# A change to a kernel

A Trainium2 kernel in raw Bass. Each change is traced through the code before it is run; then its result is given, and at the end why.

## The inputs

From the reference program:

~~~python
kernel_name = 'mk_flamingo_gated_d2_seqx_r8_4e25d2'
~~~

The reference program's inputs, by name, type and shape:

~~~text
x: float32 [64, 64, 128]
ctx_1024: float32 [64, 64, 128]
mask_BxSxS2_ff0: float32 [64, 64, 64]
g_xattn: float32 [2]
g_ffn: float32 [2]
L0_xattn_Wq: float32 [128, 128]
L0_xattn_bq: float32 [128]
L0_xattn_Wk: float32 [128, 128]
L0_xattn_bk: float32 [128]
L0_xattn_Wv: float32 [128, 128]
L0_xattn_bv: float32 [128]
L0_xattn_Wo: float32 [128, 128]
L0_xattn_bo: float32 [128]
L0_xattn_P: float32 [16, 16]
L0_ffn_router_w: float32 [8, 128]
L0_ffn_w1: float32 [8, 512, 128]
L0_ffn_w2: float32 [8, 128, 512]
L0_ffn_expert_scale: float32 [8]
L1_xattn_ln_g: float32 [128]
L1_xattn_ln_b: float32 [128]
L1_xattn_cln_g: float32 [128]
L1_xattn_cln_b: float32 [128]
L1_xattn_Wq: float32 [128, 1024]
L1_xattn_Wkv: float32 [128, 128]
L1_xattn_Wout: float32 [1024, 128]
L1_xattn_W1: float32 [128, 1024]
L1_xattn_W2: float32 [512, 128]
L1_ffn_w1: float32 [8, 128, 352]
L1_ffn_w3: float32 [8, 128, 352]
L1_ffn_w2: float32 [8, 352, 128]
~~~

## The kernel

This version passes the check below. Parts that the changes do not touch are left out, as marked.

~~~python
from contextlib import ExitStack
import concourse.bass as bass
from concourse import mybir
F32 = mybir.dt.float32
ALU = mybir.AluOpType
ACT = mybir.ActivationFunctionType
AX = mybir.AxisListType
D = 128
SEQ = 64
NSEQ = 64
TOK = 128
T = NSEQ * SEQ // TOK
H = 16
HP = H // 2
HD0 = D // H
HD1 = 64
E0 = 8
F0 = 512
FC0 = F0 // 128
REG = NSEQ * SEQ + 128
NS = (2 * NSEQ * SEQ + E0 * 127) // 128 + 1
SPARE = NS - 2 * NSEQ * SEQ // 128
ROWS = E0 * REG + SPARE * 128
GT = 4
G = T // GT
E1 = 8
F1 = 352
F1C = [(0, 128), (128, 128), (256, 96)]
CT = SEQ // E1
MLP = 512
# ... lines 31 to 36 stand in the diff
def known(n):
    return isinstance(n, int)
def after(eng, sem, n):
    if not known(n) or n > 0:
        eng.wait_ge(sem, n)
def live(t, n=T):
    return not known(t) or 0 <= t < n
def pipelined(eng, step, lead, trail, n=T, lo=4):
    hi = n - lead - (n - lead) % 2
    for s in range(-lead, lo):
        step(s, s % 2)
    with eng.Fori(0, (hi - lo) // 2) as i:
        for u in range(2):
            step(i * 2 + (lo + u), u)
    for s in range(hi, n + trail):
        step(s, s % 2)
def build(nc, x, ctx_in, mask, g_xattn, g_ffn, wqT0, bq0, wkT0, bk0, wvT0, bv0, woT0, bo0, P0,
          routerT, w1T0, w2T0, escale, ln_g, ln_b, cln_g, cln_b, wq1, wkv1, wout1, w1m, w2m,
          w1e, w3e, w2e, shape_consts, out, y_rows, o_rows):
    with ExitStack() as ctx:
        def sb(name, *shape, dtype=F32):
            return ctx.enter_context(nc.sbuf_tensor(name, [128, *shape], dtype))
        def sem(name):
            return ctx.enter_context(nc.semaphore(name))
# ... lines 61 to 68 left out
        wq0_sb = sb("wq0_sb", D)
# ... lines 70 to 74 left out
        Pc = sb("Pc", H)
# ... lines 76 to 82 left out
        wout_sb = sb("wout_sb", HP, D)
# ... lines 84 to 112 left out
        def part(which, *shape):
# ... lines 114 to 116 left out
            lo = at.get(which, 0)
            at[which] = lo + n
            assert at[which] <= SIZES[which], (which, at)
            a = arenas[which][:, lo:lo + n]
# ... lines 121 to 126 left out
        xcT = [part("ac", 4, 128) for _ in range(2)]
        qT = [part("ac", TOK) for _ in range(2)]
        kT = [part("ac", TOK) for _ in range(2)]
        KE = [part("ac", H, TOK) for _ in range(2)]
        VB = [part("ac", 2, HP, VW) for _ in range(2)]
        Ea = [part("ac", H, SEQ) for _ in range(2)]
        ETa = [part("ac", HP, TOK) for _ in range(2)]
        On = [part("ac", H, HD0) for _ in range(2)]
        OTa = [part("ac", TOK) for _ in range(2)]
        stat = [part("ac", 16) for _ in range(2)]
# ... lines 137 to 153 left out
        before = part("bd", E0, E0)
# ... lines 155 to 174 left out
        QT = [part("ac", HP, TOK) for _ in range(2)]
# ... lines 176 to 178 left out
        ETc = [part("ac", HP, TOK) for _ in range(2)]
        OTc = [part("ac", HP, TOK) for _ in range(2)]
# ... lines 181 to 184 left out
        csum = [part("ac", H) for _ in range(2)]
        cinv = [part("ac", H) for _ in range(2)]
        at["bd"] = 0
        zn = [part("bd", D) for _ in range(2)]
        dst_ = [part("bd", 16) for _ in range(2)]
        ZT = part("bd", T * TOK)
        Td = [part("bd", 512) for _ in range(2)]
        Ud = [part("bd", 512) for _ in range(3)]
        at["ac"] = 0
        RT = part("ac", T * TOK)
        PS = ctx.enter_context(nc.psum_tensor("PS", [128, 8, 512], F32))
        small_loaded = sem("small_loaded")
        x_loaded = [sem(f"x_loaded{i}") for i in range(4)]
        w0_loaded = sem("w0_loaded")
        ctx_loaded = [sem(f"ctx_loaded{u}") for u in range(2)]
        w1l_loaded = sem("w1l_loaded")
        wd_loaded = sem("wd_loaded")
        ident_zero = sem("ident_zero")
        ident_ready = sem("ident_ready")
        half_ready = sem("half_ready")
        gates_ready = sem("gates_ready")
# ... lines 206 to 213 stand in the diff
        y_n = sem("y_n"); y_tin = sem("y_tin"); y_t = sem("y_t"); r_logits = sem("r_logits"); r_rank = sem("r_rank"); r_max = sem("r_max"); r_slot = sem("r_slot")
        r_shift = sem("r_shift"); r_exp = sem("r_exp"); r_two = sem("r_two"); r_count = sem("r_count"); r_counted = sem("r_counted"); r_pos = sem("r_pos")
        yst_ready = sem("yst_ready"); ix_ready = sem("ix_ready"); pad_ix = sem("pad_ix")
        scattered = [sem(f"scattered{u}") for u in range(2)]
        padded = [sem(f"padded{e}") for e in range(E0)]; trash_zero = sem("trash_zero"); zeros_ready = sem("zeros_ready")
        consts_loaded = sem("consts_loaded"); route_const = sem("route_const")
        m_link = sem("m_link"); map_ready = sem("map_ready"); w_link = sem("w_link"); w_dif = sem("w_dif"); w_exp = sem("w_exp")
        st_loaded = [sem(f"st_loaded{u}") for u in range(2)]
        o_stored = [sem(f"o_stored{u}") for u in range(2)]
        b_ty = sem("b_ty"); b_yT = sem("b_yT"); b_h = sem("b_h"); b_t = sem("b_t"); b_u = sem("b_u"); b_tu = sem("b_tu"); b_uT = sem("b_uT")
        b_y = sem("b_y"); b_o = sem("b_o")
        g_ix = sem("g_ix"); g_sum = sem("g_sum"); g_add = sem("g_add")
        gathered = [sem(f"gathered{u}") for u in range(2)]
        c_ch = sem("c_ch"); c_ch2 = sem("c_ch2"); c_add = sem("c_add"); c_mv = sem("c_mv"); c_eps = sem("c_eps"); c_rstd = sem("c_rstd"); c_xn = sem("c_xn"); c_tin = sem("c_tin"); c_xc = sem("c_xc")
        c_kv = sem("c_kv"); c_kve = sem("c_kve"); c_q = sem("c_q"); c_qe = sem("c_qe"); c_s = sem("c_s"); c_mx = sem("c_mx")
        c_sub = sem("c_sub"); c_exp = sem("c_exp"); c_sum = sem("c_sum"); c_inv = sem("c_inv"); c_nrm = sem("c_nrm"); c_te = sem("c_te"); c_et = sem("c_et")
        c_o = sem("c_o"); c_ot = sem("c_ot"); c_h = sem("c_h"); c_t = sem("c_t"); c_g = sem("c_g"); c_u = sem("c_u"); c_out = sem("c_out"); c_res = sem("c_res")
        kb_zero = sem("kb_zero")
        d_st = sem("d_st"); d_mv = sem("d_mv"); d_eps = sem("d_eps"); d_rstd = sem("d_rstd"); d_zn = sem("d_zn"); d_tz = sem("d_tz"); d_zt = sem("d_zt")
        d_h = sem("d_h"); d_t = sem("d_t"); d_g = sem("d_g"); d_u = sem("d_u"); d_yu = sem("d_yu"); d_r = sem("d_r"); d_tr = sem("d_tr"); d_x = sem("d_x")
# ... lines 234 to 241 left out
        def _(sp):
            def load_x(i):
                sl = slice(i * LC, (i + 1) * LC)
                sp.dma_start(X[:, sl, :], x_t[:, sl, :]).then_inc(x_loaded[i], 16)
            load_x(0)
            smalls = ((wq0_sb[:, :], wqT0), (wk0_sb[:, :], wkT0), (wv0_sb[:, :], wvT0), (wo0_sb[:, :], woT0),
# ... lines 248 to 256 left out
                      (wkv_sb[:, :], wkv1), (Pc[:, :], P0), (w2m_sb[:, :, :], w2m.rearrange("(c p) d -> p c d", p=128)))
# ... lines 258 to 265 left out
            load_ctx(0, 0, a_tin, 0)
            load_ctx(1, 1, a_tin, 0)
# ... lines 268 to 271 left out
            with sp.Fori(1, T // 2) as i:
                for u in range(2):
                    load_ctx(i * 2 + u, u, a_tin, i * 2 + (u - 1))
# ... lines 275 to 282 left out
            def load_slot(i, u):
                if live(i, NS):
                    after(sp, b_ty, i - 1)
                    if known(i) and i < E0:
# ... lines 287 to 300 left out
            pipelined(sp, step_b, 3, 2, n=NS, lo=6)
            load_ctx(0, 0, a_tin, T)
            load_ctx(1, 1, a_tin, T)
# ... lines 304 to 312 left out
        def _(pool):
# ... lines 314 to 328 left out
            def rstd(t, u):
                if live(t):
                    pool.wait_ge(a_mv, t + 1)
                    pool.tensor_tensor(stat[u][:, 8:9], stat[u][:, 7:8], eps[:, 0:1], ALU.add).then_inc(a_eps, 1)
                    pool.wait_ge(a_eps, t + 1)
                    pool.tensor_tensor(stat[u][:, 9:10], stat[u][:, 8:9], minus_half[:, 0:1], ALU.pow).then_inc(a_rstd, 1)
            def scale_k(t, u):
                if live(t):
                    pool.wait_ge(a_k, t + 1)
                    pool.tensor_tensor(KE[u][:, HP:H, :], kT[u].unsqueeze(1).to_broadcast([128, HP, TOK]),
                                       Pc[:, HP:H].unsqueeze(2).to_broadcast([128, HP, TOK]), ALU.mult).then_inc(a_kep, 1)
            def add_bias(t):
                if live(t):
                    pool.wait_ge(a_xn, t + 1)
                    pool.tensor_tensor(X[:, bass.ts(t, 1), :].squeeze(1), X[:, bass.ts(t, 1), :].squeeze(1), gbo[:, :], ALU.add).then_inc(a_xb, 1)
            def rstd_y(t, u):
                if live(t):
                    pool.wait_ge(y_mv, t + 1)
                    pool.tensor_tensor(ystat[u][:, 8:9], ystat[u][:, 7:8], eps[:, 0:1], ALU.add).then_inc(y_eps, 1)
                    pool.wait_ge(y_eps, t + 1)
                    pool.tensor_tensor(ystat[u][:, 7:8], ystat[u][:, 8:9], minus_half[:, 0:1], ALU.pow).then_inc(y_rstd, 1)
                    pool.wait_ge(y_rstd, t + 1)
                    pool.tensor_copy(MR[:, bass.ts(t, 1), :].squeeze(1), ystat[u][:, 6:8]).then_inc(y_saved, 1)
            def scatter(t, u):
                if live(t):
                    pool.wait_ge(r_pos, t + 1)
                    after(pool, scattered[u], t * 16 - 16 * u)
                    pool.tensor_copy(ixs[u][:, :], POS[:, bass.ts(t, 1), :].squeeze(1)).then_inc(ix_ready, 1)
                    pool.wait_ge(ix_ready, t + 1)
                    pool.wait_ge(yst_ready, t + 1)
                    pool.tensor_tensor(pool_spare[:, :], eps[:, 0:1], eps[:, 0:1], ALU.add)
# ... lines 360 to 371 stand in the diff
            def rstd_c(t, u, k):
                if live(t):
                    pool.wait_ge(c_mv, t * 2 + (k + 1))
                    a = 12 if k == 0 else 28
                    n = 2 if k == 0 else 1
                    pool.tensor_tensor(cst[u][:, a + 4:a + 4 + n], cst[u][:, a + 1:a + 2 * n:2], eps[:, 0:n], ALU.add).then_inc(c_eps, 1)
                    pool.wait_ge(c_eps, t * 2 + (k + 1))
                    pool.tensor_tensor(cst[u][:, a + 6:a + 6 + n], cst[u][:, a + 4:a + 4 + n], minus_half[:, 0:n], ALU.pow).then_inc(c_rstd, 1)
            def divide(t, u):
                if live(t):
                    pool.wait_ge(c_inv, t + 1)
                    pool.tensor_tensor(Ec[u], Ec[u], cinv[u].unsqueeze(2).to_broadcast([128, H, SEQ]), ALU.mult).then_inc(c_nrm, 1)
            def gather(t, u):
                if live(t):
                    after(pool, gathered[u], t * 16 - 16 * u)
                    pool.tensor_copy(ixs[u][:, :], POS[:, bass.ts(t, 1), :].squeeze(1)).then_inc(g_ix, 1)
                    pool.wait_ge(g_ix, t + 1)
                    after(pool, g_sum, t - 1)
                    pool.tensor_tensor(pool_spare[:, :], eps[:, 0:1], eps[:, 0:1], ALU.add)
                    for r in range(2):
# ... lines 392 to 401 left out
            pipelined(pool, step_c, 4, 0)
# ... lines 403 to 407 left out
            with pool.Fori(0, T // 2) as i:
                for u in range(2):
                    rstd_d(i * 2 + u, u)
        @block.scalar
        def _(act):
            act.wait_ge(small_loaded, 16 * N_SMALL)
            act.activation(gates[:, :], rawg[:, :], ACT.Tanh).then_inc(gates_ready, 1)
            act.wait_ge(const_ready, 1)
            def out_t_copy(t, u):
                if live(t):
                    act.wait_ge(a_to, t + 1)
                    act.activation(OTa[u], PS[:, 7, 0:128], ACT.Identity, bias=bias0[:, 2:3]).then_inc(a_ot, 1)
            def in_copy(t, u):
                if live(t):
                    act.wait_ge(a_tin, t + 1)
                    after(act, a_qkv, t - 1)
                    act.copy(xcT[u][:, 0:2, :], PS[:, 0, 0:256].rearrange("p (a b) -> p a b", a=2)).then_inc(a_xc, 1)
                    act.copy(xcT[u][:, 2:4, :].rearrange("p b (k m) -> p b k m", k=2),
                             PS[:, 0, 128:256].rearrange("p (b m) -> p b m", b=2).unsqueeze(2).to_broadcast([128, 2, 2, SEQ])).then_inc(a_xc, 1)
            def e_t_copy(t, u):
# ... lines 428 to 440 stand in the diff
                    for k in range(2):
                        act.copy(vb[64 * k:64 * k + 64, :, :, k, 0:HD0], v[64 * k:64 * k + 64, :, :, k, :]).then_inc(a_v, 1)
            def exps(t, u):
                if live(t):
                    act.wait_ge(a_sub, t + 1)
                    act.activation(Ea[u], Ea[u], ACT.Exp).then_inc(a_exp, 1)
            def y_copy(t, u):
                if live(t):
                    act.wait_ge(y_tin, t + 1)
                    after(act, r_logits, t - 1)
                    act.copy(yt[u], PS[:, 0, 256:384]).then_inc(y_t, 1)
            def router_exp(t):
                if live(t):
                    act.wait_ge(r_shift, t + 2)
# ... lines 455 to 470 stand in the diff
                if live(i, NS):
                    act.wait_ge(b_h, i + 1)
                    after(act, b_u, i - 1)
                    act.activation(Th[u], PS[:, 1 + u, :], ACT.Tanh, scale=0.5).then_inc(b_t, 1)
            def u_t_copy(i, u):
                if live(i, NS):
                    act.wait_ge(b_tu, i + 1)
                    after(act, b_y, i - 1)
                    act.copy(UT[u], PS[:, 3 + u, :].rearrange("p (c t) -> p c t", c=FC0)).then_inc(b_uT, 1)
            def step_b(s, u):
                tanh_b(s, u)
                u_t_copy(s - 1, 1 - u)
            act.wait_ge(w_link, W_LINKS)
            pipelined(act, step_b, 0, 1, n=NS)
            def in_copy_c(t, u):
                if live(t):
                    act.wait_ge(c_tin, t + 1)
                    after(act, c_h, t - 1)
                    act.activation(xcT2[u][:, 0, :], PS[:, 0, 0:128], ACT.Identity, bias=lnv[:, 1:2], scale=lnv[:, 0:1]).then_inc(c_xc, 1)
                    act.activation(xcT2[u][:, 1, :], PS[:, 0, 128:256], ACT.Identity, bias=lnv[:, 3:4], scale=lnv[:, 2:3]).then_inc(c_xc, 1)
                    act.activation(xcT2[u][:, 2:4, :].rearrange("p b (k m) -> p b k m", k=2),
                                   PS[:, 0, 128:256].rearrange("p (b m) -> p b m", b=2).unsqueeze(2).to_broadcast([128, 2, 2, SEQ]),
                                   ACT.Identity, bias=lnv[:, 3:4], scale=lnv[:, 2:3]).then_inc(c_xc, 1)
# ... lines 494 to 513 left out
            def tanh_c(t, u):
                if live(t):
                    act.wait_ge(c_h, t + 1)
                    act.activation(tg[u], PS[:, 3, :].rearrange("p (a b) -> p a b", a=MC), ACT.Tanh, scale=0.5).then_inc(c_t, 1)
            def o_t_copy(t, u):
                if live(t):
                    act.wait_ge(c_o, t + 1)
                    act.copy(OTc[u].rearrange("p t (b l) -> p b t l", b=2),
                             PS[:, 6:8, :].rearrange("p b (t l) -> p b t l", t=HP)).then_inc(c_ot, 1)
# ... lines 523 to 531 left out
            pipelined(act, step_c, 1, 1)
# ... lines 533 to 538 left out
            for j in range(E1 * 3):
# ... lines 540 to 542 left out
                act.activation(Td[j % 2][0:n, :], PS[0:n, 2 * (j % 2), :], ACT.Tanh, scale=0.5).then_inc(d_t, 1)
        @block.vector
        def _(dve):
            for p in range(2):
                dve.memset(VB[p], 0.0).then_inc(vb_zero, 1)
            dve.wait_ge(vb_zero, 2)
            for p in range(2):
                dve.memset(VB[p][0:64, :, :, HD0:HD0 + 1], 1.0).then_inc(vb_zero, 1)
                dve.memset(VB[p][64:128, :, :, VW - 1:VW], 1.0).then_inc(vb_zero, 1)
            dve.wait_ge(small_loaded, 16 * N_SMALL)
            dve.tensor_scalar(bk_scaled[:, :], bias0[:, 1:2], HD0 ** -0.5, None, ALU.mult).then_inc(const_ready, 1)
            dve.wait_ge(gates_ready, 1)
            dve.tensor_scalar(gbo[:, :], gbo[:, :], gates[:, 0:1], None, ALU.mult).then_inc(const_ready, 1)
            dve.tensor_scalar(w2m_sb[:, :, :], w2m_sb[:, :, :], 0.5, None, ALU.mult).then_inc(const_ready, 1)
            dve.tensor_scalar(escale_sb[:, :], escale_sb[:, :], gates[:, 2:3], 0.5, ALU.mult, ALU.mult).then_inc(const_ready, 1)
            dve.tensor_scalar(gates[:, 3:4], gates[:, 3:4], 0.5, None, ALU.mult).then_inc(const_ready, 1)
            dve.wait_ge(consts_loaded, 32)
            dve.tensor_copy(before_bf[:, :], wide[:, 0:128]).then_inc(route_const, 1)
            dve.memset(ones_bf[:, :], 1.0).then_inc(route_const, 1)
            dve.tensor_copy(rows_used[:, :], consts[:, 0:E0]).then_inc(route_const, 1)
            dve.wait_ge(const_ready, 5)
            dve.wait_ge(route_const, 3)
            dve.wait_ge(ident_ready, 2)
            def xtile(t):
# ... lines 567 to 573 stand in the diff
                    dve.memset(spare[:, 1:2], 0.0)
                    dve.bn_stats(ystat[u][:, 0:6], xtile(ty)).then_inc(y_st, 1)
# ... lines 576 to 582 stand in the diff
                    dve.bn_aggr(ystat[u][:, 6:8], ystat[u][:, 0:6]).then_inc(y_mv, 1)
            def normalise_y(t, u):
                if live(t):
                    dve.wait_ge(y_rstd, t + 1)
                    after(dve, y_tin, t - 1)
                    dve.tensor_scalar(yn[u], xtile(t), ystat[u][:, 6:7], ystat[u][:, 7:8], ALU.subtract, ALU.mult).then_inc(y_n, 1)
            def rows_for_scatter(t, u):
                if live(t):
                    dve.wait_ge(y_saved, t + 1)
                    after(dve, scattered[u], t * 16 - 16 * u)
                    dve.tensor_scalar(yst[u], xtile(t), MR[:, bass.ts(t, 1), 0:1].squeeze(1), MR[:, bass.ts(t, 1), 1:2].squeeze(1),
                                      ALU.subtract, ALU.mult).then_inc(yst_ready, 1)
            v3 = [128, 2, E0]
            v4 = [128, 2, E0, E0]
            def pair(buf, t):
                return buf[:, bass.ds(t, 2), :]
            def ranked(t, k):
                dve.wait_ge(r_rank, t * LINKS + 2 * k)
            def route(t, k):
                if not live(t):
                    return
# ... lines 604 to 640 left out
                if k == 11:
                    dve.wait_ge(r_slot, t * 3 + 2)
                    dve.tensor_tensor(rows_used[:, :], rows_used[:, :], PS[:, 6, 288:296], ALU.add).then_inc(r_counted, 2)
                    for r in range(2):
                        dve.scalar_tensor_tensor(picked[:, :, r, :], pair(RK, t), float(r), slot, ALU.is_equal, ALU.mult).then_inc(r_slot, 2)
                if k == 12:
                    dve.wait_ge(r_slot, t * 3 + 6)
                    dve.reduce_sum(pair(POS, t), picked, AX.X).then_inc(r_pos, 2)
            def normalise(t, u):
                if live(t):
                    dve.wait_ge(a_rstd, t + 1)
                    after(dve, a_tin, t - 1)
                    dve.tensor_scalar(xn[u], xtile(t), stat[u][:, 6:7], stat[u][:, 9:10], ALU.subtract, ALU.mult).then_inc(a_xn, 1)
            def softmax(t, u):
                if live(t):
                    S = PS[:, 2:4, :].rearrange("p a (g m) -> p (a g) m", g=8)
                    dve.wait_ge(a_s, t + 1)
                    dve.reduce_max(mx[u], S, AX.X).then_inc(a_mx, 1)
                    dve.wait_ge(a_mx, t + 1)
                    after(dve, a_te, t - 1)
                    dve.tensor_tensor(Ea[u], S, mx[u].unsqueeze(2).to_broadcast([128, H, SEQ]), ALU.subtract).then_inc(a_sub, 1)
# ... lines 662 to 668 stand in the diff
                if live(t):
                    O = PS[:, 6, 0:HP * VW].rearrange("p (g d) -> p g d", g=H)
                    dve.wait_ge(a_av, t + 1)
                    dve.reciprocal(rs[u], O[:, :, HD0]).then_inc(a_rc, 1)
                    dve.wait_ge(a_rc, t + 1)
                    after(dve, a_to, t - 1)
                    dve.tensor_tensor(On[u], O[:, :, 0:HD0], rs[u].unsqueeze(2).to_broadcast([128, H, HD0]), ALU.mult).then_inc(a_on, 1)
            def residual(t):
                if live(t):
                    dve.wait_ge(a_pr, t + 1)
# ... lines 679 to 720 stand in the diff
                dve.memset(VC[p], 0.0).then_inc(kb_zero, 1)
            dve.wait_ge(r_counted, T)
            dve.tensor_scalar(ixp[:, :], rows_used[:, :], wide[:, 128:129], None, ALU.add).then_inc(pad_ix, 1)
            links = {"n": 0}
            def link(ins, sem_):
                links["n"] += 1
                ins.then_inc(sem_, 1)
                dve.wait_ge(sem_, links["n"])
            tile_no = consts[:, E0 + T:E0 + T + NS]
            e8 = [128, E0, E0]
            link(dve.tensor_tensor(cnt, rows_used[:, :], consts[:, 0:E0], ALU.subtract), m_link)
            link(dve.tensor_tensor(cmpj, cnt.unsqueeze(2).to_broadcast([128, E0, T]),
                                   consts[:, E0:E0 + T].unsqueeze(1).to_broadcast([128, E0, T]), ALU.is_gt), m_link)
            link(dve.reduce_sum(ntl, cmpj, AX.X), m_link)
            link(dve.tensor_tensor(before, tri[:, :, :], ntl.unsqueeze(1).to_broadcast(e8), ALU.mult), m_link)
            link(dve.reduce_sum(ends, before, AX.X), m_link)
            link(dve.scalar_tensor_tensor(shift, ends, -128.0, consts[:, 0:E0], ALU.mult, ALU.add), m_link)
            link(dve.tensor_tensor(ends, ends, ntl, ALU.add), m_link)
            link(dve.tensor_scalar(hop, ntl, -128.0, float(REG), ALU.mult, ALU.add), m_link)
            link(dve.tensor_tensor(past, tile_no.unsqueeze(2).to_broadcast([128, NS, E0]),
# ... lines 741 to 786 left out
            pipelined(dve, step_b, 1, 2, n=NS)
            def add_experts(t, u):
                if live(t):
                    dve.wait_ge(gathered[u], t * 16 + (32 - 16 * u))
                    dve.scalar_tensor_tensor(xtile(t), Gt[u][:, 0, :], CF[:, 0, bass.ts(t, 1)], xtile(t), ALU.mult, ALU.add).then_inc(g_add, 1)
                    dve.wait_ge(g_add, t + 1)
                    dve.scalar_tensor_tensor(xtile(t), Gt[u][:, 1, :], CF[:, 1, bass.ts(t, 1)], xtile(t), ALU.mult, ALU.add).then_inc(g_sum, 1)
            def stats_c(t, u):
                if live(t):
# ... lines 796 to 799 left out
                    dve.bn_stats(s[:, 0:6], xtile(t)).then_inc(c_ch, 1)
                    dve.bn_stats(s[:, 6:12], cxb[u][:, :]).then_inc(c_ch, 1)
                    dve.wait_ge(c_ch, t * 2 + 2)
                    dve.memset(spare[:, 0:1], 0.0)
                    dve.bn_aggr(s[:, 12:14], s[:, 0:6])
                    dve.bn_aggr(s[:, 14:16], s[:, 6:12]).then_inc(c_mv, 1)
            def normalise_c(t, u):
                if live(t):
# ... lines 808 to 810 left out
                    dve.tensor_scalar(xn2[u][:, 0, :], xtile(t), s[:, 12:13], s[:, 18:19], ALU.subtract, ALU.mult).then_inc(c_ch2, 1)
                    dve.tensor_scalar(xn2[u][:, 1, :], cxb[u][:, :], s[:, 14:15], s[:, 19:20], ALU.subtract, ALU.mult)
                    dve.wait_ge(c_ch2, t * 2 + 1)
                    dve.bn_stats(s[:, 20:26], xn2[u][:, 0, :]).then_inc(c_ch2, 1)
                    dve.wait_ge(c_ch2, t * 2 + 2)
                    dve.memset(spare[:, 0:1], 0.0)
                    dve.bn_aggr(s[:, 28:30], s[:, 20:26]).then_inc(c_mv, 1)
# ... lines 818 to 846 left out
            def residual_c(t):
                if live(t):
                    dve.wait_ge(c_out, t + 1)
                    dve.scalar_tensor_tensor(xtile(t), PS[:, 0, 256:384], gates[:, 1:2], xtile(t), ALU.mult, ALU.add).then_inc(c_res, 1)
# ... lines 851 to 859 left out
            pipelined(dve, step_c, 3, 2)
            dve.wait_ge(c_res, T)
            dve.wait_ge(c_tin, T)
            def stats_d(t, u):
                if live(t):
                    dve.bn_stats(dst_[u][:, 0:6], xtile(t)).then_inc(d_st, 1)
                    dve.wait_ge(d_st, t + 1)
                    dve.memset(spare[:, 0:1], 0.0)
                    dve.bn_aggr(dst_[u][:, 6:8], dst_[u][:, 0:6]).then_inc(d_mv, 1)
            def normalise_d(t, u):
                if live(t):
                    dve.wait_ge(d_rstd, t + 1)
                    after(dve, d_tz, t - 1)
                    dve.tensor_scalar(zn[u], xtile(t), dst_[u][:, 6:7], dst_[u][:, 9:10], ALU.subtract, ALU.mult).then_inc(d_zn, 1)
# ... lines 874 to 876 left out
            pipelined(dve, step_d, 1, 1)
# ... lines 878 to 880 left out
                dve.tensor_scalar(ZR[:, :, e * CT:(e + 1) * CT], PS[:, 4 + e % 2, :].rearrange("p (b s) -> p b s", s=CT),
                                  gates[:, 3:4], None, ALU.mult).then_inc(d_r, 1)
            for j in range(E1 * 3):
                n = F1C[j % 3][1]
                dve.wait_ge(d_t, j + 1)
                dve.scalar_tensor_tensor(Td[j % 2][0:n, :], Td[j % 2][0:n, :], 1.0, PS[0:n, 2 * (j % 2), :], ALU.add, ALU.mult).then_inc(d_g, 1)
                dve.wait_ge(d_g, j + 1)
                after(dve, d_yu, j - 2)
                dve.tensor_tensor(Ud[j % 3][0:n, :], Td[j % 2][0:n, :], PS[0:n, 2 * (j % 2) + 1, :], ALU.mult).then_inc(d_u, 1)
                if j % 3 == 1 and j >= 3:
                    expert_out(j // 3 - 1)
            expert_out(E1 - 1)
            for g in range(G):
                dve.wait_ge(d_tr, g + 1)
                dve.tensor_tensor(X[:, g * GT:(g + 1) * GT, :], PS[:, 6 + g % 2, :].rearrange("p (k d) -> p k d", k=GT),
                                  X[:, g * GT:(g + 1) * GT, :], ALU.add).then_inc(d_x, 1)
        @block.tensor
        def _(pe):
            def scores(t, u):
                if live(t):
# ... lines 901 to 906 stand in the diff
                            m = pe.matmul(PS[64 * b:64 * b + 64, 2 + h, :].rearrange("p (g m) -> p g m", m=SEQ),
                                          qT[u][:, 64 * b:64 * b + 64],
                                          KE[u][:, 8 * h:8 * h + 8, 64 * b:64 * b + 64], start=True, stop=True)
                    m.then_inc(a_s, 1)
            def turn_out(t, u):
                if live(t):
                    pe.wait_ge(a_on, t + 1)
                    after(pe, a_res, t)
                    pe.transpose(PS[:, 7, 0:128], On[u].rearrange("p g d -> p (g d)"), ident[:, :]).then_inc(a_to, 1)
# ... lines 916 to 929 stand in the diff
            def turn_e(t, u):
                if live(t):
                    pe.wait_ge(a_exp, t + 1)
                    after(pe, a_et, t)
                    for k in range(HP):
                        m = pe.transpose(PS[:, 4 + k // 4, 128 * (k % 4):128 * (k % 4) + 128],
                                         Ea[u][:, 2 * k:2 * k + 2, :].rearrange("p g m -> p (g m)"), ident[:, :])
                    m.then_inc(a_te, 1)
            def project(t, u):
                if live(t):
# ... lines 940 to 946 stand in the diff
            def project_out(t, u):
                if live(t):
                    pe.wait_ge(a_ot, t + 1)
                    pe.matmul(PS[:, 7, 128:256], OTa[u], wo0_sb[:, :], start=True, stop=True).then_inc(a_pr, 1)
            def values(t, u):
                if live(t):
                    pe.wait_ge(a_et, t + 1)
                    pe.wait_ge(a_v, t * 2 + 2)
                    for k in range(HP):
                        for b in range(2):
                            m = pe.matmul(PS[64 * b:64 * b + 64, 6, VW * k:VW * k + VW], ETa[u][:, k, 64 * b:64 * b + 64],
                                          VB[u][:, b, k, :], start=True, stop=True)
                    m.then_inc(a_av, 1)
            def bank6_free(s, u):
                def upto(n):
                    return max(0, min(T, n)) if known(s) else n
                after(pe, a_on, upto(s - 1))
                after(pe, r_shift, upto(s - 4 - u))
                after(pe, r_counted, upto(s - 8 + u))
            def router(t, u):
                if live(t):
                    pe.wait_ge(y_t, t + 1)
                    pe.matmul(PS[:, 6, 256 + E0 * u:256 + E0 * u + E0], yt[u], router_sb[:, :], start=True, stop=True).then_inc(r_logits, 1)
            def count(t):
                if live(t):
                    pe.wait_ge(r_two, t + 2)
                    pe.matmul(PS[:, 6, 272:280], before_bf[:, :], ohb[:, 0, :], start=True, stop=True)
                    pe.matmul(PS[:, 6, 280:288], before_bf[:, :], ohb[:, 1, :], start=True, stop=False)
                    pe.matmul(PS[:, 6, 280:288], ones_bf[:, :], ohb[:, 0, :], start=False, stop=True)
                    pe.matmul(PS[:, 6, 288:296], ones_bf[:, :], ohb[:, 0, :], start=True, stop=False)
# ... lines 977 to 987 stand in the diff
                if u == 0:
                    count(s - 8)
                values(s - 1, 1 - u)
# ... lines 991 to 997 stand in the diff
                    after(pe, b_yT, i)
                    pe.transpose(PS[:, 0, 0:128], ST[u], ident[:, :]).then_inc(b_ty, 1)
            def expert_of(i):
                return pe.value_load(emap[0:1, bass.ds(i, 1)], min_val=0, max_val=E0 - 1)
            def up(i, u):
                if live(i, NS):
                    e = expert_of(i)
                    pe.wait_ge(b_yT, i + 1)
                    after(pe, b_u, i - 1)
                    pe.matmul(PS[:, 1 + u, :], yTs[u], w1_sb[:, bass.ds(e, 1), :].squeeze(1), start=True, stop=True).then_inc(b_h, 1)
            def turn_u(i, u):
                if live(i, NS):
                    pe.wait_ge(b_u, i + 1)
                    after(pe, b_uT, i - 1)
                    for c in range(FC0):
                        m = pe.transpose(PS[:, 3 + u, 128 * c:128 * c + 128], U[u][:, 128 * c:128 * c + 128], ident[:, :])
                    m.then_inc(b_tu, 1)
            def down(i, u):
                if live(i, NS):
                    e = expert_of(i)
# ... lines 1018 to 1030 left out
            pipelined(pe, step_b, 1, 2, n=NS)
# ... lines 1032 to 1046 left out
            def queries(t, u):
                if live(t):
                    after(pe, c_u, t)
                    for k in range(HP):
# ... lines 1051 to 1053 left out
            def scores_c(t, u):
                if live(t):
# ... lines 1056 to 1058 left out
                    for k in range(HP):
# ... lines 1060 to 1064 left out
            def turn_e_c(t, u):
                if live(t):
                    pe.wait_ge(c_nrm, t + 1)
                    after(pe, c_ot, t)
                    for k in range(HP):
# ... lines 1070 to 1079 left out
            def values_c(t, u):
                if live(t):
                    pe.wait_ge(c_et, t + 1)
                    for b in range(2):
                        m = pe.matmul(PS[:, 6 + b, :].rearrange("p (t l) -> p t l", t=HP), VC[u][:, b, :, :].rearrange("p k d -> p (k d)"),
                                      ETc[u][:, :, 64 * b:64 * b + 64], start=True, stop=True)
                    m.then_inc(c_o, 1)
            def project_c(t, u):
                if live(t):
# ... lines 1089 to 1093 left out
                    for k in range(HP):
                        m = pe.matmul(PS[:, 0, 256:384], OTc[u][:, k, :], wout_sb[:, k, :], start=False, stop=(k == HP - 1))
# ... lines 1096 to 1108 left out
            pipelined(pe, step_c, 1, 1)
# ... lines 1110 to 1115 left out
            pipelined(pe, turn_z, 0, 1)
# ... lines 1117 to 1183 left out
~~~

## The check

Each version is built for the chip and then run in the instruction-level simulator with its race detector on. The run must end, and the outputs must be finite and agree with the reference within bounds. A version can fail by a data race, a semaphore race, a deadlock, NaN or inf, wrong values, a read of memory that it has not written, or a refusal by the build. The simulator fills memory that was never written with NaN and refuses most reads of bytes that still belong to an earlier tile.

## Change 1, to the kernel above

~~~diff
--- before.py
+++ after.py
@@ -31,6 +31,7 @@
 MC = MLP // 128
 EPS = 1e-5
 assert NS % 2 == 0
+KA = 3
 LINKS = 7
 W_LINKS = 19
 VW = 2 * (HD0 + 1)
@@ -206,8 +207,8 @@
         const_ready = sem("const_ready")
         vb_zero = sem("vb_zero")
         a_st = sem("a_st"); a_mv = sem("a_mv"); a_eps = sem("a_eps"); a_rstd = sem("a_rstd"); a_xn = sem("a_xn"); a_xb = sem("a_xb")
-        a_tin = sem("a_tin"); a_xc = sem("a_xc"); a_qkv = sem("a_qkv"); a_k = sem("a_k"); a_q = sem("a_q"); a_v = sem("a_v")
-        a_ked = sem("a_ked"); a_kep = sem("a_kep"); a_s = sem("a_s"); a_mx = sem("a_mx"); a_sub = sem("a_sub"); a_exp = sem("a_exp")
+        a_tin = sem("a_tin"); a_xc = sem("a_xc"); a_qk = sem("a_qk"); a_qkv = sem("a_qkv"); a_k = sem("a_k"); a_q = sem("a_q"); a_v = sem("a_v")
+        a_ked = sem("a_ked"); a_kep = sem("a_kep"); a_kea = sem("a_kea"); a_s = sem("a_s"); a_mx = sem("a_mx"); a_sub = sem("a_sub"); a_exp = sem("a_exp")
         a_te = sem("a_te"); a_et = sem("a_et"); a_av = sem("a_av"); a_rc = sem("a_rc"); a_on = sem("a_on"); a_to = sem("a_to")
         a_ot = sem("a_ot"); a_pr = sem("a_pr"); a_res = sem("a_res")
         y_st = sem("y_st"); y_mv = sem("y_mv"); y_eps = sem("y_eps"); y_rstd = sem("y_rstd"); y_saved = sem("y_saved")
@@ -360,12 +361,12 @@
                     for r in range(2):
                         pool.indirect_dma_start(y_rows, bass.IndirectOffsetOnAxis(ap=ixs[u][:, r:r + 1], axis=0), yst[u], None).then_inc(scattered[u], 16)
             def step(s, u):
-                rstd(s + 2, u)
+                scatter(s - 9, 1 - u)
                 scale_k(s + 1, 1 - u)
                 add_bias(s)
+                rstd(s + 3, 1 - u)
                 rstd_y(s - 2, u)
-                scatter(s - 9, 1 - u)
-            pipelined(pool, step, 2, 10, lo=10)
+            pipelined(pool, step, 3, 10, lo=10)
             pool.wait_ge(pad_ix, 1)
             for e in range(E0):
                 pool.indirect_dma_start(y_rows, bass.IndirectOffsetOnAxis(ap=ixp[:, e:e + 1], axis=0), zeros[:, :], None).then_inc(padded[e], 16)
@@ -428,13 +429,21 @@
                 if live(t):
                     act.wait_ge(a_te, t + 1)
                     act.copy(ETa[u], PS[:, 4:6, :].rearrange("p a (b c) -> p (a b) c", b=4)).then_inc(a_et, 1)
-            def qkv_copy(t, u):
-                if live(t):
-                    act.wait_ge(a_qkv, t + 1)
+            def qk_copy(t, u):
+                if live(t):
+                    act.wait_ge(a_qk, t + 1)
                     after(act, a_ked, t - 1)
                     after(act, a_kep, t - 1)
+                    after(act, a_kea, t - 1)
                     act.activation(kT[u], PS[:, 1, 128:256], ACT.Identity, bias=bk_scaled[:, 0:1], scale=HD0 ** -0.5).then_inc(a_k, 1)
                     act.activation(qT[u], PS[:, 1, 0:128], ACT.Identity, bias=bias0[:, 0:1]).then_inc(a_q, 1)
+                    act.wait_ge(a_k, t + 1)
+                    for g in range(HP - KA, HP):
+                        m = act.activation(KE[u][:, g, :], kT[u], ACT.Identity, scale=Pc[:, g:g + 1])
+                    m.then_inc(a_kea, 1)
+            def v_copy(t, u):
+                if live(t):
+                    act.wait_ge(a_qkv, t + 1)
                     after(act, a_av, t - 1)
                     v = PS[:, 1, 256:512].rearrange("p (b t k d) -> p b t k d", b=2, t=HP, k=2)
                     vb = VB[u].rearrange("p b t (k d) -> p b t k d", k=2)
@@ -455,16 +464,17 @@
                     after(act, r_rank, t * LINKS - (2 * LINKS - 6))
                     act.activation(ex, lg, ACT.Exp).then_inc(r_exp, 2)
             def step(s, u):
-                out_t_copy(s - 2, u)
-                in_copy(s + 1, 1 - u)
-                y_copy(s - 4, u)
-                e_t_copy(s - 1, 1 - u)
-                qkv_copy(s + 1, 1 - u)
                 if u == 0:
                     router_exp(s - 6)
+                v_copy(s, u)
+                qk_copy(s + 1, 1 - u)
+                e_t_copy(s - 1, 1 - u)
+                in_copy(s + 2, u)
+                y_copy(s - 4, u)
+                out_t_copy(s - 2, u)
                 exps(s, u)
             act.wait_ge(vb_zero, 6)
-            pipelined(act, step, 1, 10, lo=10)
+            pipelined(act, step, 2, 10, lo=10)
             act.wait_ge(w_dif, 1)
             act.activation(cw[:, 1, :], cw[:, 0, :], ACT.Exp).then_inc(w_exp, 1)
             def tanh_b(i, u):
@@ -567,7 +577,7 @@
                 return X[:, bass.ts(t, 1), :].squeeze(1)
             def stats(t, ty, u):
                 if live(t):
-                    dve.bn_stats(stat[u][:, 0:6], xtile(t)).then_inc(a_st, 1)
+                    dve.bn_stats(stat[1 - u][:, 0:6], xtile(t)).then_inc(a_st, 1)
                 if live(ty):
                     dve.wait_ge(a_res, ty + 1)
                     after(dve, y_saved, ty - 1)
@@ -576,7 +586,7 @@
                 if live(t):
                     dve.wait_ge(a_st, t + 1)
                     dve.memset(spare[:, 0:1], 0.0)
-                    dve.bn_aggr(stat[u][:, 6:8], stat[u][:, 0:6]).then_inc(a_mv, 1)
+                    dve.bn_aggr(stat[1 - u][:, 6:8], stat[1 - u][:, 0:6]).then_inc(a_mv, 1)
                 if live(ty):
                     dve.wait_ge(y_st, ty + 1)
                     dve.memset(spare[:, 2:3], 0.0)
@@ -662,7 +672,7 @@
             def scale_k(t, u):
                 if live(t):
                     dve.wait_ge(a_k, t + 1)
-                    for g in range(HP):
+                    for g in range(HP - KA):
                         m = dve.tensor_scalar(KE[u][:, g, :], kT[u], Pc[:, g:g + 1], None, ALU.mult)
                     m.then_inc(a_ked, 1)
             def normalise_out(t, u):
@@ -679,42 +689,41 @@
                     dve.wait_ge(a_xb, t + 1)
                     dve.scalar_tensor_tensor(xtile(t), PS[:, 7, 128:256], gates[:, 0:1], xtile(t), ALU.mult, ALU.add).then_inc(a_res, 1)
             def step(s, u):
-                normalise(s + 1, 1 - u)
+                normalise(s + 2, u)
+                normalise_y(s - 3, 1 - u)
+                softmax(s, u)
                 if u == 0:
                     route(s - 6, 2)
                 else:
                     route(s - 7, 6)
-                softmax(s, u)
+                residual(s - 2)
                 if u == 0:
                     route(s - 6, 3)
                 else:
                     route(s - 7, 7)
-                residual(s - 2)
-                normalise_y(s - 3, 1 - u)
+                if known(s) and s == 0:
+                    for q in x_loaded[1:]:
+                        dve.wait_ge(q, 16)
+                scale_k(s + 1, 1 - u)
                 if u == 0:
                     route(s - 6, 4)
                 else:
                     route(s - 7, 8)
-                scale_k(s + 1, 1 - u)
                 rows_for_scatter(s - 8, u)
                 if u == 0:
                     route(s - 6, 5)
                 else:
                     route(s - 7, 9)
+                stats(s + 3, s - 2, u)
                 normalise_out(s - 1, 1 - u)
                 if u == 0:
                     route(s - 8, 10)
+                    route(s - 8, 11)
+                    route(s - 8, 12)
                 else:
                     route(s - 5, 1)
-                if known(s) and s == 0:
-                    for q in x_loaded[1:]:
-                        dve.wait_ge(q, 16)
-                stats(s + 2, s - 2, u)
-                if u == 0:
-                    route(s - 8, 11)
-                    route(s - 8, 12)
             dve.wait_ge(x_loaded[0], 16)
-            pipelined(dve, step, 2, 10, lo=10)
+            pipelined(dve, step, 3, 10, lo=10)
             dve.wait_ge(a_res, T)
             for p in range(2):
                 dve.memset(KB[p], 0.0).then_inc(kb_zero, 1)
@@ -901,6 +910,7 @@
                     pe.wait_ge(a_q, t + 1)
                     pe.wait_ge(a_ked, t + 1)
                     pe.wait_ge(a_kep, t + 1)
+                    pe.wait_ge(a_kea, t + 1)
                     after(pe, a_sub, t)
                     for h in range(2):
                         for b in range(2):
@@ -916,14 +926,14 @@
             def turn_y(t, u):
                 if live(t):
                     pe.wait_ge(y_n, t + 1)
-                    after(pe, a_xc, t * 2 + 10 if not known(t) else min(2 * T, t * 2 + 10))
+                    after(pe, a_xc, t * 2 + 12 if not known(t) else min(2 * T, t * 2 + 12))
                     after(pe, y_t, t)
                     pe.transpose(PS[:, 0, 256:384], yn[u], ident[:, :]).then_inc(y_tin, 1)
             def turn_in(t, u):
                 if live(t):
                     pe.wait_ge(a_xn, t + 1)
                     after(pe, a_xc, t * 2)
-                    after(pe, y_t, t - 5)
+                    after(pe, y_t, t - 6)
                     pe.wait_ge(ctx_loaded[u], t * 8 + (16 - 8 * u))
                     pe.transpose(PS[:, 0, 0:128], xn[u], ident[:, :])
                     pe.transpose(PS[:, 0, 128:256], cxb[u][:, :], ident[:, :]).then_inc(a_tin, 1)
@@ -940,7 +950,10 @@
                     pe.wait_ge(a_xc, t * 2 + 2)
                     after(pe, a_v, t * 2)
                     pe.matmul(PS[:, 1, 128:256], wk0_sb[:, :], xcT[u][:, 1, :], start=True, stop=True)
-                    pe.matmul(PS[:, 1, 0:128], wq0_sb[:, :], xcT[u][:, 0, :], start=True, stop=True)
+                    pe.matmul(PS[:, 1, 0:128], wq0_sb[:, :], xcT[u][:, 0, :], start=True, stop=True).then_inc(a_qk, 1)
+            def project_v(t, u):
+                if live(t):
+                    pe.wait_ge(a_q, t + 1)
                     for b in range(2):
                         m = pe.matmul(PS[:, 1, 256 + 128 * b:384 + 128 * b], xcT[u][:, 2 + b, :], wv0_sb[:, :], start=True, stop=True)
                     m.then_inc(a_qkv, 1)
@@ -977,11 +990,12 @@
                     pe.matmul(PS[:, 6, 288:296], ones_bf[:, :], ohb[:, 1, :], start=False, stop=True).then_inc(r_count, 2)
             def step(s, u):
                 scores(s, u)
+                project(s + 1, 1 - u)
+                turn_e(s - 1, 1 - u)
+                turn_y(s - 4, u)
+                turn_in(s + 2, u)
                 turn_out(s - 2, u)
-                turn_y(s - 4, u)
-                turn_in(s + 1, 1 - u)
-                turn_e(s - 1, 1 - u)
-                project(s + 1, 1 - u)
+                project_v(s + 1, 1 - u)
                 project_out(s - 2, u)
                 bank6_free(s, u)
                 router(s - 4, u)
@@ -991,7 +1005,7 @@
             pe.wait_ge(small_loaded, 16 * N_SMALL)
             pe.wait_ge(ident_ready, 2)
             pe.wait_ge(route_const, 3)
-            pipelined(pe, step, 1, 10, lo=10)
+            pipelined(pe, step, 2, 10, lo=10)
             def turn_slot(i, u):
                 if live(i, NS):
                     pe.wait_ge(st_loaded[u], i * 8 + (16 - 8 * u))
~~~

### Trace

1. Hunks in order.
- `KA = 3` is new.
- Semaphores `a_qk` and `a_kea` are new.
- Pool `step`: scatter goes first, `rstd` runs at s+3 with parity 1-u, lead becomes 3.
- ACT: `qkv_copy` splits into `qk_copy` (bank 1 columns 0:256, `kT`, `qT`, plus three `KE` rows) and `v_copy` (`VB`). The step is reordered, `in_copy` runs at s+2, lead is 2.
- DVE: `stats` uses `stat[1 - u]`, `scale_k` covers 5 rows. The step is reordered, lead is 3.
- PE: `scores` waits `a_kea`. `turn_y` and `turn_in` constants move by one tile, `project_v` is split off, the step is reordered, lead is 2.

2. Trip counts. T = 64*64/128 = 32.
- Lead 3: hi = 32-3-1 = 28, so the prologue is s = -3..9, the loop is (28-10)/2 = 9 trips to s = 27, and the tail is 28..41.
- Lead 2: hi = 30, loop to s = 29.
- In the loops `live` is always true: s+3 peaks at 30, s+2 at 31, and s-9 starts at 1, all in range.
- -3 % 2 = 1, so at s = -3 `stats(0, ..)` uses `stat[0]`, and `rstd(0, 0)` and `normalise(0, 0)` at s = -2 agree. The tail reaches `scatter(31)` at s = 40.

3. `KE` coverage. DVE writes rows 0..4, ACT `range(HP - KA, HP)` = 5..7, Pool 8..15: all 16 once. ACT reads `kT[u]` after `act.wait_ge(a_k, t + 1)`, so its own write has completed. `Pc[:, g:g+1]` is a [128,1] scale operand, which the Trainium skill allows for ACTIVATE; ACT waited `small_loaded`, and `Pc` is in that list. The last of the three carries `a_kea`; the ACT queue is strict FIFO. `scores` waits all three counters.

4. Could `kT`, `qT` or `KE` be overwritten while read? For tile t, `qk_copy` waits `a_qk` t+1. On PE, `scores(t-1)` precedes `project(t)`, and matmuls complete in program order, so `scores(t-2)` has finished reading `qT[u]` and `KE[u]`. Readers of `kT[u]` for t-2 are covered by `a_ked`, `a_kep`, `a_kea` at t-1. DVE and Pool write `KE` after `a_k`, later than `a_qk`. No writer gets ahead.

5. Bank 1, where PE and ACT could collide in one bank. `project(t)` writes 0:256 after `after(pe, a_v, t * 2)`, so both `v_copy(t-1)` reads are over. ACT then reads 0:256. `project_v(t)` waits `a_q` t+1, set by the second of the two ACT reads, so PE returns only after both. `v_copy` waits `a_qkv`, and the next `project` waits `a_v`. The bank alternates strictly. Every matmul here is start and stop, so cleared written-bits lose no partial sum.

6. Bank 0 at step s = 12. `turn_y(8)` needs `a_xc` >= 28, meaning `in_copy` through 13, and `y_t` >= 8. `turn_in(14)` needs `a_xc` >= 28 and `y_t` >= 8. Could `y_copy(8)` read while `turn_in(14)` writes? On ACT `in_copy(14)` comes first and waits `a_tin` 15, so the transposes are done. The next `turn_y(9)` needs `a_xc` 30. At s = 29, t = 25 gives 62; at s = 30 the value is 64 = 2T, and s = 31 is clamped by `min`. Bank 0 stays serial.

7. `xcT[u]`: `in_copy(t)` waits `a_qkv` t-1, so `project_v(t-2)`, the last reader, has ended. `VB[u]`: `v_copy(t)` waits `a_av` t-1, so `values(t-2)` is done. `xn[u]` keeps `a_tin` t-1. `ETa[u]` for t follows `turn_e(t)`, which PE issues after `values(t-2)`. `stat[1 - u]` for s+3 reuses the slot that `normalise(s+1)` read one DVE step before; that normalise waited `a_rstd`, so Pool is finished with it too.

8. Is there a cycle among the reordered queues? Step s, first demands:
- PE `scores(s)`: `a_kea`, `a_q`, `a_ked`, `a_kep` and `a_sub`, all from step s-1.
- ACT `v_copy(s)`: `project_v(s)` and `values(s-2)`, both PE step s-1.
- PE `project(s+1)`: `v_copy(s)`. ACT `qk_copy(s+1)`: that project.
- PE `turn_e(s-1)`: `exps(s-1)`, step s-1. ACT `e_t_copy` follows.
- PE `turn_y(s-4)`: `normalise_y(s-4)`, DVE step s-1. `turn_in(s+2)`: `normalise(s+2)`, first in DVE step s, fed by Pool `rstd(s+2)` of step s-1.
- `turn_out(s-2)`: `normalise_out(s-2)` of step s-1. `project_v(s+1)`: `a_q`. `project_out(s-2)`: ACT `out_t_copy`, whose predecessors are all satisfied.
- DVE `residual(s-2)`: that project_out. `scale_k(s+1)` and `stats` come after it, and nothing before it needs them.
- Pool `rstd(s+3)`: DVE `stats` in step s, which waits no same-step Pool work beyond `add_bias(s-2)`.
No backward edge appears in the printed waits.

9. `router_exp(s-6)` now leads ACT and waits `r_shift` s-4. Which route stage raises it is left out. If it were stage 3, behind `residual(s-2)`, ACT would block `v_copy(s)`, `project(s+1)` and so that residual. Stages 1 and 2 lie before the residual: stage 1 in the previous step, stage 2 after `softmax(s)`, which needs only `scores(s)`. The printed lines do not place the increment, so this remains the chief uncertainty and not a finding.

10. Bank 6. `normalise_out(s-1)` waits `a_av` and still precedes `route(s-5, 1)` and `route(s-8, 10)`, so `values(s-1)` is not writing under them. The next PE step passes `bank6_free`: at even s, `r_shift` s-4; at odd s, `r_counted` s-7, which stage 11 of step s-1 brings to (s-1)-6 = s-7. Stages 11 and 12 now follow 10 directly, but begin with waits on `r_slot`.

11. Scatter first on Pool: at even s, `r_pos` >= s-8 comes from step s-2; at odd s stage 12 of step s-1 gives s-7. `yst_ready` for s-9 was raised by `rows_for_scatter` in DVE step s-1. The parity 1-u suits s-9. `rows_for_scatter(s-8)` waits the DMA of `scatter(s-10)`, issued in Pool step s-1.

12. Inputs: `stats(0..2)` run before the other x waits; at s = 0 those waits precede `stats(3)`. The first wait covers the first of four eight-tile chunks, hence tiles 0 to 2. `turn_in` still waits `ctx_loaded[u]`, and the loader needs `a_tin` only up to t-1, that is `turn_in(t-2)`.

13. Weighing: no data race or value change survives. The riskiest new access is PE's `project_v` write into bank 1 beside ACT's reads, closed by `pe.wait_ge(a_q, t + 1)`. The residual risk is a deadlock through the unseen `r_shift` stage. The forecast is a pass.

Verdict before the run: it passes the check (chance of passing: 80 in 100).

### Result

The version passed the check.

## Why change 1 passed

A near version deadlocked:

~~~text
DeadlockException: Deadlock detected!
simulate(): machine quiescent with 25 timeline(s) still parked — deadlock:
  core 0 I-1276: parked on SemWait { wait: SyncWait { sync_type: semaphore, id: 137, ant_name: Some("a_av"), wait_mode: sem_ge_imm, wait_value: Some(1), wait_reg: None }, receive_overhead_ns: 8 }
  core 0 I-2070: parked on SemWait { wait: SyncWait { sync_type: semaphore, id: 137, ant_name: Some("a_av"), wait_mode: sem_ge_imm, wait_value: Some(1), wait_reg: None }, receive_overhead_ns: 7 }
[cut]
~~~

From that version to this one (the hunks that bear on the fault; 4 others are left out):

~~~diff
--- before.py
+++ after.py
@@ -430,7 +430,7 @@
                     act.wait_ge(a_te, t + 1)
                     act.copy(ETa[u], PS[:, 4:6, :].rearrange("p a (b c) -> p (a b) c", b=4)).then_inc(a_et, 1)
-            def qkv_copy(t, u):
-                if live(t):
-                    act.wait_ge(a_qkv, t + 1)
+            def qk_copy(t, u):
+                if live(t):
+                    act.wait_ge(a_qk, t + 1)
                     after(act, a_ked, t - 1)
                     after(act, a_kep, t - 1)
@@ -438,4 +438,11 @@
                     act.activation(kT[u], PS[:, 1, 128:256], ACT.Identity, bias=bk_scaled[:, 0:1], scale=HD0 ** -0.5).then_inc(a_k, 1)
                     act.activation(qT[u], PS[:, 1, 0:128], ACT.Identity, bias=bias0[:, 0:1]).then_inc(a_q, 1)
+                    act.wait_ge(a_k, t + 1)
+                    for g in range(HP - KA, HP):
+                        m = act.activation(KE[u][:, g, :], kT[u], ACT.Identity, scale=Pc[:, g:g + 1])
+                    m.then_inc(a_kea, 1)
+            def v_copy(t, u):
+                if live(t):
+                    act.wait_ge(a_qkv, t + 1)
                     after(act, a_av, t - 1)
                     v = PS[:, 1, 256:512].rearrange("p (b t k d) -> p b t k d", b=2, t=HP, k=2)
@@ -464,5 +467,6 @@
                 if u == 0:
                     router_exp(s - 6)
-                qkv_copy(s + 1, 1 - u)
+                v_copy(s, u)
+                qk_copy(s + 1, 1 - u)
                 e_t_copy(s - 1, 1 - u)
                 in_copy(s + 2, u)
~~~

The easiest break was ACT's wait on `a_av`, because ACT itself feeds the event it waits for. `values(s - 1)` on PE waits `a_et`, which `e_t_copy(s - 1)` raises on ACT.

In the near version, `qkv_copy(s + 1, 1 - u)` stood before `e_t_copy(s - 1, 1 - u)` and contained `after(act, a_av, t - 1)`. At s = 1, t = 2, so it needed `a_av` >= 1, raised by `values(0)`. That needs `a_et` >= 1 from `e_t_copy(0)`, queued behind the blocked wait: a cycle. The message shows two instructions parked on `a_av` at 1. Likely one is this wait and the other DVE's `normalise_out(0)`; the engines are not named.

Here `v_copy(s, u)` holds that wait, one step later. At s = 2 it again asks for `a_av` >= 1, but `e_t_copy(0)` already ran in ACT step 1. `qk_copy(s + 1)` has no `a_av` wait, so `e_t_copy` is reachable.

The original kernel was protected by placing `e_t_copy` before `qkv_copy` in `step`. The deciding rule comes from the code's waits and in-order queues: a wait must not precede, on its own queue, the instruction that leads to its increment. The skill page states ScalarE's queue is strict FIFO. The near version's order on a chip was not run.

The trace in hindsight. The forecast was right. Step 8 decided it: `v_copy(s)` needs `values(s-2)`, from PE step s-1, fed by `e_t_copy(s-2)` of ACT step s-1.

Two details are false, neither harmful. Step 8, "no same-step Pool work beyond `add_bias(s-2)`": `add_bias(s)` runs in step s, so `add_bias(s-2)` belongs to Pool step s-2. Step 9, "needs only `scores(s)`": `softmax(s)` also has `after(dve, a_te, t - 1)`, met by `turn_e(s-2)` in PE step s-1.

Step 9 rested on the left-out route stages. Step 12 inferred eight-tile chunks, since `LC` is not printed. The pass settles in the simulator that the `r_shift` placement causes no deadlock there.

To carry over. When copies on one engine are reordered inside a pipelined step, follow each wait through the other engines and check that it does not depend on an instruction placed later on the same queue, as `a_av` did through `values` and `e_t_copy`.
